# A change to a kernel

A Trainium2 kernel in raw Bass. Each change is traced through the code before it is run; then its result is given, and at the end why.

## The inputs

From the reference program:

~~~python
kernel_name = 'mk_seq_preln_d1_jaxref_r4_6215c9'
~~~

The reference program's inputs, by name, type and shape:

~~~text
L0_attn_x: float32 [8, 1024, 256]
L0_attn_in_proj_w: float32 [1024, 256]
L0_attn_conv_w: float32 [512, 512, 4]
L0_attn_conv_b: float32 [512]
L0_attn_dt_w: float32 [512, 512]
L0_attn_dt_b: float32 [512]
L0_attn_A_log: float32 [512, 16]
L0_attn_D: float32 [512]
L0_attn_B_w: float32 [16, 512]
L0_attn_C_w: float32 [16, 512]
L0_attn_out_w: float32 [256, 512]
L0_ffn_gate_w: float32 [8, 256]
L0_ffn_w_gate: float32 [8, 256, 352]
L0_ffn_w_up: float32 [8, 256, 352]
L0_ffn_w_down: float32 [8, 352, 256]
L0_ffn_sw_gate: float32 [256, 352]
L0_ffn_sw_up: float32 [256, 352]
L0_ffn_sw_down: float32 [352, 256]
L0_ffn_shared_gate_w: float32 [1, 256]
~~~

## The kernel

This version passes the check below. Parts that the changes do not touch are left out, as marked.

~~~python
from contextlib import ExitStack
import concourse.bass as bass
from concourse import mybir
F32 = mybir.dt.float32
F32R = mybir.dt.float32r
I32 = mybir.dt.int32
U32 = mybir.dt.uint32
ALU = mybir.AluOpType
ACT = mybir.ActivationFunctionType
AX = mybir.AxisListType
BATCH, SEQ, DM = 8, 1024, 256
DI, NS, TAPS = 512, 16, 4
EXPERTS, HID = 8, 352
TOK = BATCH * SEQ
P = 128
TC = 256
CHUNKS = TOK // TC
PER_SEQ = SEQ // TC
NT = TC // P
KM = DM // P
KD = DI // P
FFNS = EXPERTS + 1
HB = 3
HROWS = [P, P, HID - 2 * P]
UNITS = HB
PICKS = 2
TILE = TC
CAP = TOK + TILE
TILES = TOK * PICKS // TILE + EXPERTS
XG_ROWS = EXPERTS * CAP + TILE
OUT_ROWS = TOK + TILE
HALO = TAPS - 1
NEAR = 4
PIECES = NS // NEAR
THRING = 2 * HB
VRING = 8
RING = 4
# ... lines 38 to 49 stand in the diff
        self.pair, self.par = pair, par
        self.index = pair * 2 + par
    def plus(self, n):
        k = self.par + n
        return Chunk(self.pair + k // 2, k % 2)
    def fixed(self):
        return isinstance(self.index, int)
def wait(eng, sem, value):
    if not isinstance(value, int) or value > 0:
# ... lines 59 to 71 stand in the diff
            return ctx.enter_context(nc.sbuf_tensor(name, shape, dt))
        def sem(name):
            return ctx.enter_context(nc.semaphore(name))
        w_gu = sb("w_gu", [P, KM, 2 * HID])
        w_dn = sb("w_dn", [P, HB, DM])
# ... lines 77 to 79 left out
        w_bc = sb("w_bc", [P, KD, 2 * NS])
        w_out = sb("w_out", [P, KD, DM])
        w_rt = sb("w_rt", [P, KM, FFNS])
        ident = sb("ident", [P, P])
        diag_d = sb("diag_d", [P, KD, P])
        vec = sb("vec", [P, 3, KD])
# ... lines 86 to 100 left out
        mask = sb("mask", [P, 1])
        x_in = [sb(f"x_in{i}", [P, NT, DM]) for i in range(2)]
        p_st = sb("p_st", [P, NT, 6])
        p_mv = sb("p_mv", [P, NT, 2])
        p_var = sb("p_var", [P, NT])
        p_rstd = sb("p_rstd", [P, NT])
# ... lines 107 to 127 stand in the diff
        o_var = sb("o_var", [P, NT])
        o_rstd = sb("o_rstd", [P, NT])
# ... lines 130 to 146 left out
        picked = sb("picked", [P, PICKS, NT, EXPERTS])
        dest_f = sb("dest_f", [P, PICKS * NT])
        dest = [sb(f"dest{i}", [P, PICKS * NT], U32) for i in range(2)]
        token_i = sb("token_i", [P, NT], I32)
        token_f = sb("token_f", [P, NT])
# ... lines 152 to 162 stand in the diff
        tab = sb("tab", [P, 2, TILES], I32)
        tab_zero = sb("tab_zero", [P, EXPERTS], I32)
        parts = [("t_gu", KM, 2 * HID), ("t_dn", HB, DM), ("xt", NT, ROW), ("xtT", KM, TILE), ("yt", NT, DM)]
        assert max(2 * sum(k * n for _, k, n in parts), KD * (TAPS * DI + DM) + KM * DI) <= (VRING + RING + 2) * KD * TC
        late = room[:, :, :, :].rearrange("p r b t -> p (r b t)")
        views, at = {}, 0
        for name, k, n in parts:
            views[name] = []
# ... lines 171 to 176 stand in the diff
        raw_x = late[:, KD * TAPS * DI:KD * (TAPS * DI + DM)].rearrange("p (m i) -> p m i", m=KD)
        ids = [sb(f"ids{i}", [P, NT], U32) for i in range(2)]
        wts = [sb(f"wts{i}", [P, NT]) for i in range(2)]
        hid = sb("hid", [P, THRING, TC])
        up = sb("up", [P, 2, TC])
        banks = [ctx.enter_context(nc.psum_tensor(f"bank{i}", [P, 512], F32)) for i in range(8)]
        tr_bank, pr_bank, o_bank, v_bank = banks[0:2], banks[2:4], banks[4], banks[5:8]
# ... lines 184 to 195 left out
        low_done = sem("low_done")
        x_loaded = [sem(f"x_loaded{i}") for i in range(2)]
# ... lines 198 to 203 stand in the diff
        p_rstd_ready = sem("p_rstd_ready")
        xn_ready = sem("xn_ready")
        pr_ready = sem("pr_ready")
        halo_done = sem("halo_done")
        xn_low = sem("xn_low")
        evac = sem("evac")
# ... lines 210 to 215 stand in the diff
        v_mul = sem("v_mul")
        v_ready = sem("v_ready")
        clip_done = sem("clip_done")
# ... lines 219 to 231 stand in the diff
        xn2_ready = sem("xn2_ready")
        r_in_ready = sem("r_in_ready")
# ... lines 234 to 237 left out
        x1_stored = [sem(f"x1_stored{i}") for i in range(2)]
# ... lines 239 to 260 left out
        EARLY_LOADS, RAW_LOADS = 11, 2
        def v_slot(n, h):
# ... lines 263 to 271 stand in the diff
            body.start()
            c0 = Chunk(0, 0)
            body(c0, None, c0.plus(1), c0.plus(2))
            with body.eng.Fori(0, (CHUNKS - 4) // 2) as i:
                for c in (Chunk(i, 1), Chunk(i, 1).plus(1)):
# ... lines 277 to 296 left out
        def _(sp):
            def sp_wait(sem_, value):
                wait(sp, sem_, value)
                sp.sem_inc(sp_settled, 1)
            def load_x(c):
# ... lines 302 to 313 stand in the diff
                sp_wait(v_mul, c.index * NS + NEAR * (p - 1))
                src = b_scratch[c.par, NEAR * p:NEAR * (p + 1), :].rearrange("n t -> (n t)") \
# ... lines 316 to 321 stand in the diff
            class Body(Phases):
                eng = sp
                def start(self):
                    for i in range(2):
                        sp.sem_inc(x1_stored[i], 16)
                    load_x(Chunk(0, 0))
                    load_x(Chunk(0, 1))
                    sp.dma_start(raw_x, wx).then_inc(w_raw, 16)
                    sp.dma_start(raw_conv, wconv).then_inc(w_raw, 16)
                    sp.dma_start(vec[:, 0, :], conv_b).then_inc(w_early, 16)
                    sp.dma_start(vec[:, 1, :], dt_b).then_inc(w_early, 16)
                    sp.dma_start(vec[:, 2, :], d_skip).then_inc(w_early, 16)
                    sp.dma_start(a_raw[:, :, :], a_log).then_inc(w_early, 16)
                    sp.dma_start(w_dt[:, :, :], wdt).then_inc(w_early, 16)
                    sp.dma_start(w_bc[:, :, :], wbc).then_inc(w_early, 16)
                    sp.dma_start(raw_z, wz).then_inc(w_early, 16)
                    sp.dma_start(w_out[:, :, :], wout).then_inc(w_early, 16)
                    sp.dma_start(w_rt[:, :, :], wgate).then_inc(w_early, 16)
                    sp.dma_start(w_gu[:, :, :], wgu[EXPERTS, :, :, :]).then_inc(w_early, 16)
                    sp.dma_start(w_dn[:, :, :], wd[EXPERTS, :, :, :]).then_inc(w_early, 16)
# ... lines 342 to 358 stand in the diff
                    sp.wait_ge(tab_ready, 1)
                    for e in range(EXPERTS):
                        row = sp.value_load(tab_zero[0:1, e:e + 1], min_val=0, max_val=XG_ROWS - TILE)
                        sp.dma_start(xg_rows(row), zeros[:, :, :]).then_inc(zero_done, 16)
                    sp.wait_ge(zero_done, 16 * EXPERTS)
                    for i in range(2):
                        sp.wait_ge(scat_done[i], CHUNKS // 2 * PICKS * NT * 16 + 16)
                    self.load_tokens(Chunk(0, 0))
                def load_tokens(self, t):
                    row = sp.value_load(tab[0:1, 1, bass.ds(t.index, 1)], min_val=0, max_val=XG_ROWS - TILE)
                    sp_wait(o_ready, POST_USES * CHUNKS + t.index - 1)
                    sp_wait(ids_ready, t.index - 1)
                    sp.dma_start(xt[t.par], xg_rows(row)).then_inc(xt_loaded[t.par], 16)
                def tile(self, t, last):
                    e = sp.value_load(tab[0:1, 0, bass.ds(t.index, 1)], min_val=0, max_val=EXPERTS)
                    sp_wait(gu_ready, (counted(t).index - 1) * UNITS)
# ... lines 375 to 378 left out
                    sp_wait(dn_ready, counted(t).index + HEAD)
# ... lines 380 to 384 left out
            for i in range(2):
                sp.wait_ge(sent[i], 16 * NT * (TILES // 2))
        @block.tensor
        def _(pe):
            mm = nc.tensor.matmul
            def transposes(bank, tiles):
                for n, tile in enumerate(tiles):
                    last = nc.tensor.transpose(bank[:, n * P:(n + 1) * P], tile, ident[:, :])
# ... lines 393 to 403 stand in the diff
                        pe.wait_ge(xn_low, c.index + 1)
                    for n, (t, b) in enumerate((t, b) for t in range(TAPS) for b in range(KM)):
                        last = mm(pr_bank[1 - half][:, j * TC:(j + 1) * TC], w_conv[w_part][:, t, b, col:col + P],
                                  xnT[x_part][:, b, t:t + TC], start=(n == 0 and (x_part, w_part) == PASSES[0]),
                                  stop=(n == TAPS * KM - 1 and (x_part, w_part) == PASSES[-1]))
                if j == 1:
                    last.then_inc(pr_ready, 1)
            def proj_dt(c, half):
                pe.wait_ge(evac, c.index * EVACS + 3)
                for j in range(2):
# ... lines 414 to 454 stand in the diff
                for k in range(NT):
                    for b in range(KD):
                        last = mm(o_bank[:, k * DM:(k + 1) * DM], yT[:, b, k * P:(k + 1) * P], w_out[:, b, :],
                                  start=(b == 0), stop=(b == KD - 1))
                last.then_inc(o_ready, 1)
            def post_norm(c):
                pe.wait_ge(xn2_ready, c.index * NT + NT)
                pe.wait_ge(o_free, c.index * POST_USES + 3 + HEAD)
                transposes(o_bank, [xn2[c.par][:, k, b * P:(b + 1) * P] for b in range(KM) for k in range(NT)]) \
                    .then_inc(o_ready, 1)
            def post_route(c):
                pe.wait_ge(o_free, c.index * POST_USES + 4 + HEAD)
# ... lines 467 to 502 left out
            def tile_transpose(t):
                pe.wait_ge(xt_loaded[t.par], t.pair * 16 + 16)
                pe.wait_ge(o_free, CHUNKS * POST_USES + t.index + HEAD)
                transposes(o_bank, [xt[t.par][:, k, b * P:(b + 1) * P] for b in range(KM) for k in range(NT)]) \
                    .then_inc(o_ready, 1)
# ... lines 508 to 521 stand in the diff
                    pe.sem_inc(dn_ready, 1 + HEAD)
                    pe.wait_ge(w_raw, 16 * RAW_LOADS)
# ... lines 524 to 534 left out
                    proj_norm(Chunk(0, 0))
                    for slot in range(NS):
                        project(Chunk(0, 0), slot)
                    proj_norm(Chunk(0, 1))
# ... lines 539 to 546 stand in the diff
                        if post and slot == 3:
                            post_out(post)
# ... lines 549 to 565 left out
                def tile(self, t, last):
                    c = counted(t)
                    pe.wait_ge(o_free, CHUNKS * POST_USES + t.index + 1 + HEAD)
                    pe.wait_ge(gu_loaded[t.par], t.pair * 16 + 16)
# ... lines 570 to 578 left out
                def tile_down(self, t):
                    pe.wait_ge(dn_loaded[t.par], t.pair * 16 + 16)
# ... lines 581 to 583 left out
        def _(act):
            af = nc.scalar.activation
            def decays(c, n):
                if n == 0:
                    act.wait_ge(dt_ready, c.index + 1)
                wait(act, half_ready, halves(c, n - RING + 1))
                for b in range(KD):
                    last = af(da[n % RING][:, b, :], dt[c.par][:, b, :], ACT.Exp, scale=neg_a[:, b, n:n + 1])
# ... lines 592 to 598 stand in the diff
                act.wait_ge(half_ready, halves(c, n + 1))
                src = v[n % VRING][:, :, TC - 1]
                if c.par:
                    if n == 0:
                        act.wait_ge(mask_done, c.pair + 1)
# ... lines 604 to 617 stand in the diff
                       bias=shift[:, k:k + 1]).then_inc(ready, 1)
            def norm_apply(c):
                act.wait_ge(p_rstd_ready, c.index * 2 + 2)
                normed(x_in[c.par], x_in[c.par], p_rstd, p_shift, xn_ready)
            def take_normed(c):
                act.wait_ge(pr_ready, c.index * PROJ_USES + 1)
# ... lines 624 to 626 left out
                else:
                    act.wait_ge(xn_low, c.index)
                    if c.par == 0:
                        act.wait_ge(mask_done, c.pair)
                    for part in xnT:
                        tail = part[:, :, TC:TC + HALO]
                        if c.par == 0:
                            af(part[:, :, 0:HALO], tail, ACT.Copy, scale=mask[:, 0:1]).then_inc(halo_done, 1)
                        else:
                            af(part[:, :, 0:HALO], tail, ACT.Copy).then_inc(halo_done, 1)
                    act.wait_ge(halo_done, c.index * 2)
                af(xnT[0][:, :, HALO:HALO + TC], pr_bank[0][:, :].rearrange("p (b t) -> p b t", b=KM), ACT.Copy) \
                    .then_inc(evac, 1)
            def project(c, slot):
                done = c.index * PROJ_USES
                if slot in (2, 4):
                    h = slot // 2 - 1
# ... lines 644 to 675 stand in the diff
                    act.wait_ge(o_ready, c.index * POST_USES + h + 1)
                    af(yT[:, 2 * h:2 * h + 2, :], o_bank[:, :].rearrange("p (b t) -> p b t", b=2), ACT.Copy) \
                        .then_inc(o_free, 1)
                if slot == 5:
                    act.wait_ge(o_rstd_ready, c.index * 2 + 2)
                    act.wait_ge(scat_done[c.par], c.pair * PICKS * NT * 16 + 16)
                    normed(xn2[c.par], x1[c.par], o_rstd, o_shift, xn2_ready)
                if slot == 6:
                    act.wait_ge(o_ready, c.index * POST_USES + 4)
                    af(xn2T[:, :, :], o_bank[:, :].rearrange("p (b t) -> p b t", b=KM), ACT.Copy).then_inc(o_free, 1)
                if slot == 9:
                    act.wait_ge(r_in_ready, c.index * 2 + 2)
                    af(r_exp[:, :, :], r_in[:, :, :], ACT.Exp).then_inc(r_exp_ready, 1)
            def gate(c, u, tiled):
# ... lines 690 to 693 left out
                af(hid[0:rows, hid_slot(c, u), :], bank[0:rows, 0:TC], ACT.Tanh, scale=0.5).then_inc(th_ready, 1)
                act.wait_ge(h_ready, c.index * UNITS + u + HEAD)
                af(up[0:rows, (c.par + u) % 2, :], bank[0:rows, TC:2 * TC], ACT.Copy).then_inc(up_ready, 1)
            class Body(Phases):
                eng = act
                def start(self):
                    act.sem_inc(up_ready, 1 + HEAD)
                    act.wait_ge(w_early, 16 * EARLY_LOADS)
                    af(a_exp[:, :, :], a_raw[:, :, :], ACT.Exp).then_inc(a_exp_done, 1)
                    for n in range(TAPS * KM):
# ... lines 704 to 706 left out
                        af(w_conv[0][:, n // KM, n % KM, :], banks[n][:, :], ACT.Copy).then_inc(comp_done, 1)
                    af(w_z[0][:, :, :], raw_z, ACT.Copy).then_inc(comp_done, 1)
# ... lines 709 to 719 left out
                def __call__(self, scan, post, proj, norm):
                    def ahead(n):
                        return (None, 0) if not scan else (scan, n) if n < NS else (proj, n - NS)
                    for slot in range(NS):
# ... lines 724 to 731 stand in the diff
                            project(proj, slot)
                        if norm and slot == 4:
                            norm_apply(norm)
                        if post:
                            for u in units_of(slot):
                                gate(post, u, False)
# ... lines 738 to 744 stand in the diff
                            decays(c, n)
                        if norm and slot == NS - 1:
# ... lines 747 to 749 left out
                def turned(self, t):
                    act.wait_ge(o_ready, CHUNKS * POST_USES + t.index + 1)
                    af(xtT[t.par], o_bank[:, :].rearrange("p (b t) -> p b t", b=KM), ACT.Copy).then_inc(o_free, 1)
# ... lines 753 to 763 left out
                def tile_out(self, t):
                    act.wait_ge(dn_ready, counted(t).index + 2 + HEAD)
                    if not (t.fixed() and t.pair == 0):
                        act.wait_ge(sent[t.par], t.pair * NT * 16)
                    act.wait_ge(ids_ready, t.index + 1)
                    for k in range(NT):
                        last = af(yt[t.par][:, k, :], dn_bank(True)[:, k * DM:(k + 1) * DM], ACT.Copy,
                                  scale=wts[t.par][:, k:k + 1])
                    last.then_inc(yt_ready, 1)
                    act.wait_ge(yt_ready, t.index + 1)
                    act.sem_inc(mix_done, 1)
# ... lines 775 to 798 stand in the diff
                    .then_inc(done, 1)
                pool.wait_ge(done, c.index * 2 + 1)
                nc.gpsimd.tensor_tensor(out=shift[:, :], in0=neg[:, :], in1=out[:, :], op=ALU.mult) \
                    .then_inc(done, 1)
            def scatter(c, n):
                pool.wait_ge(dest_ready, c.index * 2 + n + 1)
                pool.sem_inc(pool_settled, 1)
# ... lines 806 to 810 left out
            def hidden(c, u):
# ... lines 812 to 814 left out
                block_ = hid[0:rows, hid_slot(c, u), :]
                nc.gpsimd.tensor_tensor(out=block_, in0=block_, in1=up[0:rows, (c.par + u) % 2, :], op=ALU.mult) \
                    .then_inc(h_ready, 1)
            class Body(Phases):
                eng = pool
                def start(self):
# ... lines 821 to 853 left out
                        .then_inc(a_max_done, 1)
                    for n in range(MUL_LEAD):
# ... lines 856 to 868 stand in the diff
                            rstd(p_rstd, p_var, p_neg, p_shift, p_var_ready, p_rstd_ready, norm)
# ... lines 870 to 876 left out
                def before_tiles(self):
                    for i in range(2):
                        pool.wait_ge(x1_stored[i], 16 * (CHUNKS // 2) + 16)
# ... lines 880 to 902 left out
        def _(dve):
# ... lines 904 to 906 left out
            class Steps:
                def __init__(self, sem_, per, c):
                    self.sem, self.per, self.c, self.k = sem_, per, c, 0
                def did(self, ins):
                    self.k += 1
                    ins.then_inc(self.sem, 1)
                def sync(self):
                    dve.wait_ge(self.sem, self.c.index * self.per + self.k)
            def stats(c, src, st, mv, var, neg, step, ready, done):
                wait(dve, done, c.index * 2)
# ... lines 917 to 925 left out
            def norm_stats(c):
                dve.wait_ge(x_loaded[c.par], c.pair * 16 + 16)
                wait(dve, xn_ready, c.index * NT)
                stats(c, x_in[c.par], p_st, p_mv, p_var, p_neg, Steps(norm_step, NORM_STEPS, c), p_var_ready, p_rstd_ready)
            def low_normed(c):
                dve.wait_ge(evac, c.index * EVACS + 1)
                vec_e.tensor_tensor(out=xnT[1][:, :, HALO:HALO + TC],
# ... lines 933 to 945 stand in the diff
                vec_e.scalar_tensor_tensor(out=g, in0=g, scalar=1.0, in1=pr_bank[k][:, :], op0=ALU.add,
                                           op1=ALU.mult).then_inc(zs_done, 1)
            def scans(c, n, flag):
                with dve.If(flag > 0):
                    dve.wait_ge(da_ready, c.index * NS + n + 1)
                    vec_e.tensor_scalar_max(da[n % RING][:, :, :], da[n % RING][:, :, :], CLIP_EXP).then_inc(clip_done, 1)
# ... lines 952 to 1000 stand in the diff
                    dve.wait_ge(o_ready, c.index * POST_USES + 5)
                    vec_e.tensor_copy(lg[:, :, :], o_bank[:, 0:NT * FFNS].rearrange("p (k e) -> p k e", k=NT)) \
                        .then_inc(o_free, 1)
                    dve.wait_ge(o_free, c.index * POST_USES + 5 + HEAD)
# ... lines 1005 to 1010 left out
                    vec_e.tensor_scalar_mul(r_in[:, 1, :], lg[:, :, EXPERTS], -1.0).then_inc(r_in_ready, 1)
# ... lines 1012 to 1075 left out
            def tile_table():
                done = [0]
                def did(ins):
                    done[0] += 1
                    ins.then_inc(table_step, 1)
                    dve.wait_ge(table_step, done[0])
# ... lines 1082 to 1103 left out
            class Body(Phases):
                eng = dve
                def start(self):
# ... lines 1107 to 1141 left out
                    proj_dt(Chunk(0, 0))
                    proj_gate(Chunk(0, 0), 0)
                    proj_gate(Chunk(0, 0), 1)
                def __call__(self, scan, post, proj, norm):
# ... lines 1146 to 1165 stand in the diff
                        if norm and slot == 2:
                            norm_stats(norm)
# ... lines 1168 to 1174 left out
                def tile(self, t, last):
                    dve.wait_ge(xt_loaded[t.par], t.pair * 16 + 16)
                    if not (t.fixed() and t.pair == 0):
                        dve.wait_ge(sent[t.par], t.pair * NT * 16)
# ... lines 1179 to 1223 left out
~~~

## The check

Each version is built for the chip and then run in the instruction-level simulator with its race detector on. The run must end, and the outputs must be finite and agree with the reference within bounds. A version can fail by a data race, a semaphore race, a deadlock, NaN or inf, wrong values, a read of memory that it has not written, or a refusal by the build. The simulator fills memory that was never written with NaN and refuses most reads of bytes that still belong to an earlier tile.

## Change 1, to the kernel above

~~~diff
--- before.py
+++ after.py
@@ -38,12 +38,12 @@
 V_BANKS = 3
 MUL_LEAD, DECAY_LEAD = 5, 2
 PASSES = [(0, 0), (0, 1), (1, 0)]
-AIDED = range(12, 14)
+BY_POOL = [0, 2, 4, 6, 8, 10, 12]
 ROW = DM + 4
 ID_COL, W_COL = DM, DM + 1
 LN_EPS, STATE_EPS, DT_MIN, DT_MAX, CLIP = 1e-5, 1e-6, 1e-4, 1.0, 5.0
 CLIP_EXP = 0.006737946999085467
-EVACS, PROJ_USES, POST_USES = 8, 10, 6
+EVACS, PROJ_USES, POST_USES = 4, 8, 6
 HEAD = 1
 class Chunk:
     def __init__(self, pair, par):
@@ -59,13 +59,17 @@
         eng.wait_ge(sem, value)
 UNIT_SLOT = [11, 12, 13]
 DOWN_SLOT, MIX_SLOT = 14, 15
+def pool_products(n):
+    return sum(1 for m in BY_POOL if m < n)
+def dve_products(n):
+    return n - pool_products(n)
 def units_of(slot):
     return [u for u in range(UNITS) if UNIT_SLOT[u] == slot]
 def build(nc, x, wx, wconv, wz, wdt, wbc, wout, conv_b, dt_b, d_skip, a_log, wgate, wgu, wd, out):
     x_v = x.rearrange("(c k p) d -> c p k d", p=P, k=NT)
     out_v = out[0:TOK, :].rearrange("(c k p) d -> c p k d", p=P, k=NT)
     xg = nc.dram_tensor("x_by_expert", [XG_ROWS, ROW], F32, kind="Internal").ap()
-    b_scratch = nc.dram_tensor("b_scratch", [2, NS, TC], F32, kind="Internal").ap()
+    b_scratch = nc.dram_tensor("b_scratch", [2, 2 * NS, TC], F32, kind="Internal").ap()
     ctx = ExitStack()
     with ctx:
         def sb(name, shape, dt=F32):
@@ -107,21 +111,19 @@
         p_neg = sb("p_neg", [P, NT])
         p_shift = sb("p_shift", [P, NT])
         xnT = [sb(f"xnT{i}", [P, KM, HALO + TC], F32R) for i in range(2)]
-        uT = sb("uT", [P, KD, TC])
-        b_row = sb("b_row", [NS, TC])
-        dtu = [sb(f"dtu{i}", [P, KD, TC]) for i in range(2)]
+        uT = [sb(f"uT{i}", [P, KD, TC]) for i in range(2)]
+        b_row = sb("b_row", [2 * NS, TC])
+        dtu = sb("dtu", [P, KD, TC])
         zs = [sb(f"zs{i}", [P, NT, DI]) for i in range(2)]
-        c_tok = [sb(f"c_tok{i}", [P, NT, NS]) for i in range(2)]
-        acc = [sb(f"acc{i}", [P, NT, DI]) for i in range(2)]
+        y_tok = sb("y_tok", [P, NT, DI])
         b_all = [sb(f"b_all{i}", [P, NEAR, TC]) for i in range(2)]
+        c_all = [sb(f"c_all{i}", [P, NEAR, TC]) for i in range(PIECES)]
         room = sb("room", [P, VRING + RING + 2, KD, TC])
         v = [room[:, i, :, :] for i in range(VRING)]
         da = [room[:, VRING + i, :, :] for i in range(RING)]
         dt = [room[:, VRING + RING + i, :, :] for i in range(2)]
-        aid = [sb(f"aid{i}", [P, DI]) for i in range(2)]
         carry = sb("carry", [P, NS, KD])
         yT = sb("yT", [P, KD, TC])
-        x_res = sb("x_res", [P, NT, DM])
         x1 = [sb(f"x1_{i}", [P, NT, DM]) for i in range(2)]
         o_st = sb("o_st", [P, NT, 6])
         o_mv = sb("o_mv", [P, NT, 2])
@@ -152,11 +154,8 @@
         base = sb("base", [P, EXPERTS])
         first_row = sb("first_row", [P, EXPERTS])
         n_tok = sb("n_tok", [P, EXPERTS])
-        n_gt = sb("n_gt", [P, EXPERTS, TOK // TILE])
         n_tiles = sb("n_tiles", [P, EXPERTS])
         n_incl = sb("n_incl", [P, EXPERTS])
-        past = sb("past", [P, TILES, EXPERTS])
-        past_t = sb("past_t", [P, TILES, EXPERTS])
         t_exp = sb("t_exp", [P, TILES])
         t_used = sb("t_used", [P, TILES])
         t_row = sb("t_row", [P, TILES])
@@ -171,6 +170,10 @@
             for _ in range(2):
                 views[name].append(late[:, at:at + k * n].rearrange("p (k n) -> p k n", k=k))
                 at += k * n
+        spare = 2 * sum(k * n for _, k, n in parts)
+        n_gt = late[:, spare + 2 * TILES * EXPERTS:spare + 2 * TILES * EXPERTS + EXPERTS * (TOK // TILE)]             .rearrange("p (e t) -> p e t", e=EXPERTS)
+        past, past_t = (late[:, spare + i * TILES * EXPERTS:spare + (i + 1) * TILES * EXPERTS]
+                        .rearrange("p (t e) -> p t e", t=TILES) for i in range(2))
         t_gu, t_dn, xt, xtT, yt = (views[name] for name, _, _ in parts)
         raw_z = late[:, KD * (TAPS * DI + DM):KD * (TAPS * DI + DM) + KM * DI].rearrange("p (k i) -> p k i", k=KM)
         raw_conv = late[:, 0:KD * TAPS * DI].rearrange("p (m t j) -> p m t j", m=KD, t=TAPS)
@@ -198,6 +201,10 @@
         res_loaded = sem("res_loaded")
         b_written = sem("b_written")
         b_loaded = [sem(f"b_loaded{i}") for i in range(2)]
+        c_loaded = [sem(f"c_loaded{i}") for i in range(PIECES)]
+        pool_product = sem("pool_product")
+        dve_product = sem("dve_product")
+        dve_kept = sem("dve_kept")
         mask_done = sem("mask_done")
         norm_step = sem("norm_step")
         p_var_ready = sem("p_var_ready")
@@ -210,6 +217,7 @@
         b_ready = sem("b_ready")
         zt_ready = sem("zt_ready")
         zs_done = sem("zs_done")
+        sig_ready = sem("sig_ready")
         dt_ready = sem("dt_ready")
         dtu_ready = sem("dtu_ready")
         da_ready = sem("da_ready")
@@ -219,13 +227,9 @@
         half_ready = sem("half_ready")
         carry_done = sem("carry_done")
         tr_ready = sem("tr_ready")
-        taken = [sem(f"taken{i}") for i in range(NT)]
-        aid_ready = sem("aid_ready")
-        aid_added = sem("aid_added")
         y_ready = sem("y_ready")
         o_ready = sem("o_ready")
         o_free = sem("o_free")
-        x1_ready = sem("x1_ready")
         post_step = sem("post_step")
         o_var_ready = sem("o_var_ready")
         o_rstd_ready = sem("o_rstd_ready")
@@ -263,9 +267,14 @@
             return v_bank[(2 * n + h) % V_BANKS]
         def halves(c, n):
             return (c.index * NS + n) * 2
-        def bank_free(c, n, h):
+        def products(c, n):
+            return c.index * len(BY_POOL) + pool_products(n), (c.index * dve_products(NS) + dve_products(n)) * 2
+        def before(c, n, h):
             k = 2 * n + h
-            return halves(c, 0) + (k - V_BANKS + 1 if k >= V_BANKS else min(k - 1, 0))
+            if k >= V_BANKS:
+                return c, (k - V_BANKS) // 2, (k - V_BANKS) % 2
+            last = [m for m in range(2 * NS) if m % V_BANKS == k][-1]
+            return c.plus(-1), last // 2, last % 2
         def hid_slot(c, u):
             return (u + c.par * UNITS) % THRING
         def run(body):
@@ -302,12 +311,14 @@
                 sp_wait(pr_ready, c.plus(-2).index * PROJ_USES + 1)
                 sp.dma_start(x_in[c.par][:, :, :], x_v[c.index, :, :, :]).then_inc(x_loaded[c.par], 16)
             def load_res(c):
-                sp_wait(x1_ready, c.index)
-                sp.dma_start(x_res[:, :, :], x_v[c.index, :, :, :]).then_inc(res_loaded, 16)
+                sp_wait(x1_stored[c.par], c.pair * 16 + 16)
+                sp.dma_start(x1[c.par][:, :, :], x_v[c.index, :, :, :]).then_inc(res_loaded, 16)
             def write_b(c):
                 sp_wait(b_ready, c.index + 1)
                 sp_wait(b_loaded[0], c.plus(-1).index * 32)
                 sp_wait(b_loaded[1], c.plus(-1).index * 32)
+                for p in range(PIECES):
+                    sp_wait(c_loaded[p], c.plus(-1).index * 16)
                 sp.dma_start(b_scratch[c.par, :, :], b_row[:, :]).then_inc(b_written, 16)
             def load_b(c, p):
                 sp_wait(b_written, c.index * 16 + 16)
@@ -316,6 +327,14 @@
                     .partition_broadcast(P)
                 sp.dma_start(b_all[p % 2][:, :, :].rearrange("p n t -> p (n t)"), src) \
                   .then_inc(b_loaded[p % 2], 16)
+            def load_c(c, p):
+                sp_wait(b_written, c.index * 16 + 16)
+                by_pool, by_dve = products(c.plus(-1), NEAR * (p + 1))
+                sp_wait(pool_product, by_pool)
+                sp_wait(dve_product, by_dve)
+                src = b_scratch[c.par, NS + NEAR * p:NS + NEAR * (p + 1), :].rearrange("n t -> (n t)") \
+                    .partition_broadcast(P)
+                sp.dma_start(c_all[p][:, :, :].rearrange("p n t -> p (n t)"), src).then_inc(c_loaded[p], 16)
             def store(c):
                 sp_wait(mix_done, c.index + 1 + HEAD)
                 sp.dma_start(out_v[c.index, :, :, :], x1[c.par][:, :, :]).then_inc(x1_stored[c.par], 16)
@@ -342,17 +361,22 @@
                     write_b(Chunk(0, 0))
                     load_b(Chunk(0, 0), 0)
                     load_b(Chunk(0, 0), 1)
+                    for p in range(PIECES - 1):
+                        load_c(Chunk(0, 0), p)
                 def __call__(self, scan, post, proj, norm):
                     if norm:
                         load_x(norm)
                     if scan:
+                        load_c(scan, PIECES - 1)
                         load_b(scan, 2)
+                        load_b(scan, 3)
                         load_res(scan)
-                        load_b(scan, 3)
                     if proj:
                         write_b(proj)
                         load_b(proj, 0)
                         load_b(proj, 1)
+                        for p in range(PIECES - 1):
+                            load_c(proj, p)
                     if post:
                         store(post)
                 def before_tiles(self):
@@ -393,11 +417,12 @@
                 return last
             def proj_norm(c):
                 pe.wait_ge(xn_ready, c.index * NT + NT)
-                wait(pe, evac, c.index * EVACS - 1)
+                wait(pe, zs_done, c.index * NT - 1)
                 transposes(pr_bank[0], [x_in[c.par][:, k, b * P:(b + 1) * P] for b in range(KM) for k in range(NT)]) \
                     .then_inc(pr_ready, 1)
             def proj_conv(c, half, j):
                 pe.wait_ge(evac, c.index * EVACS + 1)
+                wait(pe, zs_done, c.index * NT)
                 col = (2 * half + j) * P
                 for x_part, w_part in PASSES:
                     if x_part:
@@ -414,41 +439,46 @@
                     col = (2 * half + j) * P
                     for b in range(KD):
                         last = mm(pr_bank[1 - half][:, j * TC:(j + 1) * TC], w_dt[:, b, col:col + P],
-                                  uT[:, b, :], start=(b == 0), stop=(b == KD - 1))
+                                  uT[c.par][:, b, :], start=(b == 0), stop=(b == KD - 1))
                 last.then_inc(pr_ready, 1)
             def proj_bc(c):
-                pe.wait_ge(evac, c.index * EVACS + 4)
+                pe.wait_ge(dt_ready, c.index * 2 + 1)
                 for b in range(KD):
-                    mm(pr_bank[1][0:NS, 0:TC], w_bc[:, b, 0:NS], uT[:, b, :], start=(b == 0), stop=(b == KD - 1))
-                for k in range(NT):
-                    for b in range(KD):
-                        last = mm(pr_bank[1][:, TC + k * NS:TC + (k + 1) * NS], uT[:, b, k * P:(k + 1) * P],
-                                  w_bc[:, b, NS:2 * NS], start=(b == 0), stop=(b == KD - 1))
+                    last = mm(pr_bank[1][0:2 * NS, 0:TC], w_bc[:, b, :], uT[c.par][:, b, :], start=(b == 0),
+                              stop=(b == KD - 1))
                 last.then_inc(pr_ready, 1)
             def proj_z(c, k):
-                pe.wait_ge(evac, c.index * EVACS + 5 + k)
+                if k == 0:
+                    pe.wait_ge(dt_ready, c.index * 2 + 2)
+                else:
+                    pe.wait_ge(evac, (c.index + 1) * EVACS)
                 for n, (b, (x_part, w_part)) in enumerate((b, q) for b in range(KM) for q in PASSES):
                     last = mm(pr_bank[k][:, :], xnT[x_part][:, b, HALO + k * P:HALO + (k + 1) * P],
                               w_z[w_part][:, b, :], start=(n == 0), stop=(n == KM * len(PASSES) - 1))
                 last.then_inc(pr_ready, 1)
-            def proj_skip(c, k):
-                pe.wait_ge(zs_done, c.index * NT + k + 1)
-                for b in range(KD):
-                    last = mm(pr_bank[k][:, b * P:(b + 1) * P], uT[:, b, k * P:(k + 1) * P], diag_d[:, b, :],
-                              start=True, stop=True)
-                last.then_inc(pr_ready, 1)
+            def skip(c):
+                wait(pe, y_ready, c.index * NT)
+                for k in range(NT):
+                    for b in range(KD):
+                        mm(tr_bank[k][:, b * P:(b + 1) * P], uT[c.par][:, b, k * P:(k + 1) * P], diag_d[:, b, :],
+                           start=(b == 0), stop=False, skip_group_check=True)
             def state_transpose(c, n):
-                pe.wait_ge(half_ready, halves(c, n + 1))
+                by_pool, by_dve = products(c, n + 1)
+                if n in BY_POOL:
+                    pe.wait_ge(pool_product, by_pool)
+                else:
+                    pe.wait_ge(dve_product, by_dve)
                 for k in range(NT):
-                    wait(pe, taken[k], c.index * NS + n)
-                    transposes(tr_bank[k], [v[n % VRING][:, b, k * P:(k + 1) * P] for b in range(KD)]) \
-                        .then_inc(tr_ready, 1)
+                    for b in range(KD):
+                        last = mm(tr_bank[k][:, b * P:(b + 1) * P], v[n % VRING][:, b, k * P:(k + 1) * P], ident[:, :],
+                                  is_transpose=True, start=False, stop=(n == NS - 1), skip_group_check=True)
+                last.then_inc(tr_ready, 1)
             def post_y(c, h):
-                pe.wait_ge(y_ready, c.index + 1)
+                pe.wait_ge(y_ready, c.index * NT + NT)
                 wait(pe, o_free, c.index * POST_USES + h + HEAD)
                 if h == 0:
                     pe.wait_ge(mix_done, c.index + HEAD)
-                transposes(o_bank, [acc[c.par][:, k, b * P:(b + 1) * P]
+                transposes(o_bank, [y_tok[:, k, b * P:(b + 1) * P]
                                     for b in (2 * h, 2 * h + 1) for k in range(NT)]).then_inc(o_ready, 1)
             def post_out(c):
                 pe.wait_ge(o_free, c.index * POST_USES + 2 + HEAD)
@@ -508,14 +538,12 @@
             def project(c, slot):
                 if slot < 4:
                     proj_conv(c, slot // 2, slot % 2)
-                if slot in (5, 6):
-                    proj_dt(c, slot - 5)
+                if slot in (4, 5):
+                    proj_dt(c, slot - 4)
                 if slot == 8:
                     proj_bc(c)
                 if slot in (9, 10):
                     proj_z(c, slot - 9)
-                if slot in (13, 14):
-                    proj_skip(c, slot - 13)
             class Body(Phases):
                 eng = pe
                 def start(self):
@@ -539,8 +567,12 @@
                 def __call__(self, scan, post, proj, norm):
                     for slot in range(NS):
                         if slot == 0 and post:
+                            state_transpose(post, NS - 2)
                             state_transpose(post, NS - 1)
-                        if slot > 0 and scan:
+                        if slot == 2 and scan:
+                            skip(scan)
+                        if slot > 0 and slot % 2 == 0 and scan:
+                            state_transpose(scan, slot - 2)
                             state_transpose(scan, slot - 1)
                         if post and slot in (1, 2):
                             post_y(post, slot - 1)
@@ -592,7 +624,11 @@
                 last.then_inc(da_ready, 1)
             def add_eps(c, n, h):
                 act.wait_ge(v_mul, c.index * NS + n + 1)
-                wait(act, half_ready, bank_free(c, n, h))
+                c_, n_, h_ = before(c, n, h)
+                if n_ in BY_POOL:
+                    wait(act, half_ready, halves(c_, n_) + h_ + 1)
+                elif not (c.fixed() and c.index == 0 and c_ is not c):
+                    act.wait_ge(dve_kept, products(c_, n_)[1] + h_ + 1)
                 af(v_slot(n, h)[:, :], v[n % VRING][:, 2 * h:2 * h + 2, :].rearrange("p b t -> p (b t)"), ACT.Identity,
                    bias=eps_col[:, 0:1]).then_inc(v_ready, 1)
             def keep_last(c, n):
@@ -604,14 +640,6 @@
                     af(carry[:, n, :], src, ACT.Copy, scale=mask[:, 0:1]).then_inc(carry_done, 1)
                 else:
                     af(carry[:, n, :], src, ACT.Copy).then_inc(carry_done, 1)
-            def aid_product(c, n):
-                i = n - AIDED[0]
-                act.wait_ge(tr_ready, c.index * NS * NT + NT * n + NT)
-                wait(act, aid_added, c.index * len(AIDED) + i - 1)
-                af(aid[i % 2][:, :], tr_bank[1][:, :], ACT.Copy, scale=c_tok[c.par][:, 1, n:n + 1]) \
-                    .then_inc(taken[1], 1)
-                act.wait_ge(taken[1], c.index * NS + n + 1)
-                act.sem_inc(aid_ready, 1)
             def normed(dst, src, scale, shift, ready):
                 for k in range(NT):
                     af(dst[:, k, 0:DM], src[:, k, :], ACT.Identity, scale=scale[:, k:k + 1],
@@ -644,32 +672,28 @@
                     act.wait_ge(pr_ready, done + 2 + h)
                     for j in range(2):
                         b = 2 * h + j
-                        last = af(uT[:, b, :], pr_bank[1 - h][:, j * TC:(j + 1) * TC], ACT.Identity,
+                        last = af(uT[c.par][:, b, :], pr_bank[1 - h][:, j * TC:(j + 1) * TC], ACT.Identity,
                                   bias=vec[:, 0, b:b + 1])
                     last.then_inc(evac, 1)
-                if slot == 7:
+                if slot == 6:
                     for h in range(2):
                         act.wait_ge(pr_ready, done + 4 + h)
                         for j in range(2):
                             b = 2 * h + j
-                            last = af(dt[c.par][:, b, :], pr_bank[1 - h][:, j * TC:(j + 1) * TC], ACT.Sigmoid,
-                                      bias=vec[:, 1, b:b + 1])
-                        last.then_inc(evac, 1)
+                            block_ = pr_bank[1 - h][:, j * TC:(j + 1) * TC]
+                            last = af(block_, block_, ACT.Sigmoid, bias=vec[:, 1, b:b + 1])
+                        last.then_inc(sig_ready, 1)
                 if slot == 8:
                     act.wait_ge(pr_ready, done + 6)
                     wait(act, b_written, c.index * 16)
-                    af(b_row[:, :], pr_bank[1][0:NS, 0:TC], ACT.Copy).then_inc(b_ready, 1)
-                    af(c_tok[c.par][:, :, :], pr_bank[1][:, TC:TC + NT * NS].rearrange("p (k n) -> p k n", k=NT),
-                       ACT.Copy).then_inc(evac, 1)
+                    af(b_row[:, :], pr_bank[1][0:2 * NS, 0:TC], ACT.Copy).then_inc(evac, 1)
+                    act.wait_ge(evac, (c.index + 1) * EVACS)
+                    act.sem_inc(b_ready, 1)
                 if slot in (9, 10):
                     k = slot - 9
                     act.wait_ge(pr_ready, done + 7 + k)
-                    wait(act, y_ready, c.index - 1)
+                    wait(act, y_ready, c.index * NT - NT)
                     af(zs[c.par][:, k, :], pr_bank[k][:, :], ACT.Tanh, scale=0.5).then_inc(zt_ready, 1)
-                if slot in (14, 15):
-                    k = slot - 14
-                    act.wait_ge(pr_ready, done + 9 + k)
-                    af(acc[c.par][:, k, :], pr_bank[k][:, :], ACT.Copy).then_inc(evac, 1)
             def finish(c, slot):
                 if slot in (1, 2):
                     h = slot - 1
@@ -724,8 +748,6 @@
                         c, n = ahead(slot + 1)
                         if c:
                             add_eps(c, n, 1)
-                        if scan and slot - 1 in AIDED:
-                            aid_product(scan, slot - 1)
                         if post:
                             finish(post, slot)
                         if proj:
@@ -738,7 +760,7 @@
                         c, n = ahead(slot + 2)
                         if c:
                             add_eps(c, n, 0)
-                        if scan:
+                        if scan and slot in BY_POOL:
                             keep_last(scan, slot)
                         c, n = ahead(slot + DECAY_LEAD)
                         if c:
@@ -775,24 +797,29 @@
             run(Body())
         @block.gpsimd
         def _(pool):
+            def dt_times_u(c):
+                pool.wait_ge(dt_ready, c.index * 2 + 2)
+                wait(pool, v_mul, c.index * NS)
+                nc.gpsimd.tensor_tensor(out=dtu[:, :, :], in0=dt[c.par][:, :, :], in1=uT[c.par][:, :, :],
+                                        op=ALU.mult).then_inc(dtu_ready, 1)
+                pool.wait_ge(dtu_ready, c.index + 1)
+            def c_times_state(c, n):
+                pool.wait_ge(half_ready, halves(c, n + 1))
+                pool.wait_ge(carry_done, products(c, n + 1)[0])
+                pool.wait_ge(c_loaded[n // NEAR], c.index * 16 + 16)
+                row = c_all[n // NEAR][:, n % NEAR:n % NEAR + 1, :].to_broadcast([P, KD, TC])
+                s = v[n % VRING][:, :, :]
+                nc.gpsimd.tensor_tensor(out=s, in0=s, in1=row, op=ALU.mult).then_inc(pool_product, 1)
             def b_times_dtu(c, n):
                 piece = n // NEAR
                 if n == 0:
-                    pool.wait_ge(dtu_ready, c.index + 1)
+                    dt_times_u(c)
                 if n % NEAR == 0:
                     pool.wait_ge(b_loaded[piece % 2], (c.index * 2 + piece // 2 + 1) * 16)
-                wait(pool, tr_ready, c.index * NS * NT + NT * (n - VRING + 1))
-                wait(pool, carry_done, c.index * NS + n - VRING + 1)
+                wait(pool, tr_ready, c.index * NS + n - VRING + 1)
                 row = b_all[piece % 2][:, n % NEAR:n % NEAR + 1, :].to_broadcast([P, KD, TC])
-                nc.gpsimd.tensor_tensor(out=v[n % VRING][:, :, :], in0=dtu[c.par][:, :, :], in1=row, op=ALU.mult) \
+                nc.gpsimd.tensor_tensor(out=v[n % VRING][:, :, :], in0=dtu[:, :, :], in1=row, op=ALU.mult) \
                     .then_inc(v_mul, 1)
-            def aid_sum(c, n):
-                i = n - AIDED[0]
-                pool.wait_ge(aid_ready, c.index * len(AIDED) + i + 1)
-                pool.wait_ge(taken[1], c.index * NS + n)
-                wait(pool, aid_added, c.index * len(AIDED) + i)
-                a = acc[c.par][:, 1, :]
-                nc.gpsimd.tensor_tensor(out=a, in0=a, in1=aid[i % 2][:, :], op=ALU.add).then_inc(aid_added, 1)
             def rstd(out, var, neg, shift, ready, done, c):
                 pool.wait_ge(ready, c.index + 1)
                 nc.gpsimd.tensor_tensor(out=out[:, :], in0=var[:, :], in1=neg_half[:, :], op=ALU.pow) \
@@ -856,13 +883,13 @@
                         b_times_dtu(Chunk(0, 0), n)
                 def __call__(self, scan, post, proj, norm):
                     for slot in range(NS):
+                        if scan and slot - 1 in BY_POOL:
+                            c_times_state(scan, slot - 1)
                         n = slot + MUL_LEAD
                         if scan and n < NS:
                             b_times_dtu(scan, n)
                         if scan and proj and n >= NS:
                             b_times_dtu(proj, n - NS)
-                        if scan and slot - 1 in AIDED:
-                            aid_sum(scan, slot - 1)
                         if post and slot == 4:
                             rstd(o_rstd, o_var, o_neg, o_shift, o_var_ready, o_rstd_ready, post)
                         if norm and slot == 2:
@@ -933,13 +960,12 @@
                                     in0=pr_bank[0][:, :].rearrange("p (b t) -> p b t", b=KM),
                                     in1=xnT[0][:, :, HALO:HALO + TC], op=ALU.subtract).then_inc(xn_low, 1)
             def proj_dt(c):
-                dve.wait_ge(evac, c.index * EVACS + 5)
-                d = dt[c.par][:, :, :]
-                vec_e.tensor_scalar(out=d, in0=d, scalar1=DT_MIN, scalar2=DT_MAX, op0=ALU.max, op1=ALU.min) \
-                    .then_inc(dt_ready, 1)
-                dve.wait_ge(dt_ready, c.index + 1)
-                vec_e.tensor_tensor(out=dtu[c.par][:, :, :], in0=d, in1=uT[:, :, :], op=ALU.mult) \
-                    .then_inc(dtu_ready, 1)
+                for h in range(2):
+                    dve.wait_ge(sig_ready, c.index * 2 + h + 1)
+                    vec_e.tensor_scalar(out=dt[c.par][:, 2 * h:2 * h + 2, :],
+                                        in0=pr_bank[1 - h][:, :].rearrange("p (j t) -> p j t", j=2),
+                                        scalar1=DT_MIN, scalar2=DT_MAX, op0=ALU.max, op1=ALU.min) \
+                        .then_inc(dt_ready, 1)
             def proj_gate(c, k):
                 dve.wait_ge(zt_ready, c.index * NT + k + 1)
                 g = zs[c.par][:, k, :]
@@ -952,49 +978,50 @@
                     dve.wait_ge(clip_done, c.index * NS + n + 1)
                     settle()
                 dve.wait_ge(da_ready, c.index * NS + n + 1)
-                wait(dve, carry_done, c.plus(-1).index * NS + n + 1)
+                by_pool, by_dve = products(c.plus(-1), n + 1)
+                if n in BY_POOL:
+                    wait(dve, carry_done, by_pool)
+                else:
+                    wait(dve, dve_kept, by_dve)
                 for h in range(2):
                     dve.wait_ge(v_ready, halves(c, n) + h + 1)
                     for j in range(2):
                         b = 2 * h + j
                         init = 0.0 if c.fixed() and c.index == 0 else carry[:, n, b:b + 1]
-                        s = v[n % VRING][:, b, :]
-                        last = vec_e.tensor_tensor_scan(s, da[n % RING][:, b, :], v_slot(n, h)[:, j * TC:(j + 1) * TC],
-                                                        init, ALU.mult, ALU.add)
+                        p = v_slot(n, h)[:, j * TC:(j + 1) * TC]
+                        s = v[n % VRING][:, b, :] if n in BY_POOL else p
+                        last = vec_e.tensor_tensor_scan(s, da[n % RING][:, b, :], p, init, ALU.mult, ALU.add)
                     last.then_inc(half_ready, 1)
             def c_times_state(c, n):
+                dve.wait_ge(c_loaded[n // NEAR], c.index * 16 + 16)
+                row = c_all[n // NEAR][:, n % NEAR:n % NEAR + 1, :].to_broadcast([P, 2, TC])
+                for h in range(2):
+                    dve.wait_ge(half_ready, halves(c, n) + h + 1)
+                    vec_e.tensor_tensor(out=v[n % VRING][:, 2 * h:2 * h + 2, :],
+                                        in0=v_slot(n, h)[:, :].rearrange("p (j t) -> p j t", j=2), in1=row,
+                                        op=ALU.mult).then_inc(dve_product, 1)
+                    last = v_slot(n, h)[:, :].rearrange("p (j t) -> p j t", j=2)[:, :, TC - 1]
+                    kept = carry[:, n, 2 * h:2 * h + 2]
+                    if c.par:
+                        vec_e.tensor_scalar(out=kept, in0=last, scalar1=mask[:, 0:1], scalar2=None, op0=ALU.mult)                             .then_inc(dve_kept, 1)
+                    else:
+                        vec_e.tensor_copy(kept, last).then_inc(dve_kept, 1)
+            def post_gate(c):
+                dve.wait_ge(tr_ready, (c.index + 1) * NS)
+                dve.wait_ge(zs_done, (c.index + 1) * NT)
                 for k in range(NT):
-                    if k == 1 and n in AIDED:
-                        continue
-                    if n == 0:
-                        dve.wait_ge(evac, c.index * EVACS + 8)
-                    dve.wait_ge(tr_ready, c.index * NS * NT + NT * n + k + 1)
-                    if k == 1 and AIDED and n == AIDED[-1] + 1:
-                        dve.wait_ge(aid_added, (c.index + 1) * len(AIDED))
-                    if n > 0:
-                        dve.wait_ge(taken[k], c.index * NS + n)
-                    a = acc[c.par][:, k, :]
-                    vec_e.scalar_tensor_tensor(out=a, in0=tr_bank[k][:, :], scalar=c_tok[c.par][:, k, n:n + 1],
-                                               in1=a, op0=ALU.mult, op1=ALU.add).then_inc(taken[k], 1)
-            def post_gate(c):
-                for k in range(NT):
-                    dve.wait_ge(taken[k], (c.index + 1) * NS)
-                dve.wait_ge(zs_done, (c.index + 1) * NT)
-                a = acc[c.par][:, :, :]
-                vec_e.scalar_tensor_tensor(out=a, in0=a, scalar=0.5, in1=zs[c.par][:, :, :], op0=ALU.mult,
-                                           op1=ALU.mult).then_inc(y_ready, 1)
+                    vec_e.scalar_tensor_tensor(out=y_tok[:, k, :], in0=tr_bank[k][:, :], scalar=0.5,
+                                               in1=zs[c.par][:, k, :], op0=ALU.mult, op1=ALU.mult) \
+                        .then_inc(y_ready, 1)
             def finish(c, slot, step):
                 if slot == 0:
                     post_gate(c)
                 if slot == 4:
                     dve.wait_ge(o_ready, c.index * POST_USES + 3)
                     dve.wait_ge(res_loaded, c.index * 16 + 16)
-                    dve.wait_ge(x1_stored[c.par], c.pair * 16 + 16)
                     r = x1[c.par][:, :, :].rearrange("p k d -> p (k d)")
-                    step.did(vec_e.tensor_tensor(out=r, in0=o_bank[:, :], in1=x_res[:, :, :]
-                                                 .rearrange("p k d -> p (k d)"), op=ALU.add))
+                    step.did(vec_e.tensor_tensor(out=r, in0=o_bank[:, :], in1=r, op=ALU.add))
                     step.sync()
-                    dve.sem_inc(x1_ready, 1)
                     dve.sem_inc(o_free, 1)
                     stats(c, x1[c.par], o_st, o_mv, o_var, o_neg, step, o_var_ready, o_rstd_ready)
                 if slot == 8:
@@ -1146,20 +1173,20 @@
                     step = Steps(post_step, POST_STEPS, post) if post else None
                     for slot in range(NS):
                         if slot == 2 and scan and not scan.par:
-                            wait(dve, carry_done, scan.index * NS)
+                            by_pool, by_dve = products(scan, 0)
+                            wait(dve, carry_done, by_pool)
+                            wait(dve, dve_kept, by_dve)
                             vec_e.tensor_scalar(out=mask[:, :], in0=mask[:, :], scalar1=-1.0, scalar2=1.0,
                                                 op0=ALU.mult, op1=ALU.add).then_inc(mask_done, 1)
                         if scan:
                             scans(scan, slot, self.flag)
                         if slot == 0 and proj:
                             low_normed(proj)
-                        if slot == 0 and post:
-                            c_times_state(post, NS - 1)
-                        if slot > 0 and scan:
-                            c_times_state(scan, slot - 1)
+                        if scan and slot not in BY_POOL:
+                            c_times_state(scan, slot)
                         if post:
                             finish(post, slot, step)
-                        if proj and slot == 8:
+                        if proj and slot == 7:
                             proj_dt(proj)
                         if proj and slot in (12, 13):
                             proj_gate(proj, slot - 12)
~~~

### Trace

1. Hunks in order.
- Constants: `AIDED` becomes `BY_POOL` (7 entries); EVACS 4, PROJ_USES 8.
- Helpers `pool_products`, `dve_products`; `b_scratch` grows to [2, 32, 256].
- SBUF: `uT` doubled, `dtu` single, `b_row` [32, 256], new `y_tok` and `c_all[0..3]`; `c_tok`, `acc`, `aid`, `x_res` removed.
- `n_gt`, `past`, `past_t` become views of `late`.
- New semaphores `c_loaded`, `pool_product`, `dve_product`, `dve_kept`, `sig_ready`; `taken`, `aid_*`, `x1_ready` removed.
- `products` and `before` replace `bank_free`.
- SP: `load_res` targets `x1`; new `load_c`; `write_b` waits `c_loaded`.
- PE: new waits in the projections; `skip` and `state_transpose` accumulate in `tr_bank`; new schedule.
- ACT: `add_eps` waits, sigmoid in place in PSUM, `keep_last` only for pool states.
- Pool: `dt_times_u`, `c_times_state`.
- DVE: `proj_dt` from PSUM, scan in place in `v_bank`, new `c_times_state`, `post_gate`, mask waits.

2. Space. Per partition, added: `uT` 4096, `y_tok` 4096, `c_all` 16384, total 24576. Removed: one `dtu` 4096, `acc` 8192, `aid` 4096, `x_res` 2048, `c_tok` 256, `n_gt` 1024, `past` and `past_t` 4608, total 24320. Net growth is 256 bytes, and the total cannot be formed. Views: parts are 1408+768+520+512+512 = 3720, so `spare` = 7440. TILES = 72, the views end at 7440+1152+256 = 8848 elements, within 14336 and clear of the tile views. Their order against the scans lies in `tile_table`, which is left out.

3. Counts per chunk. `evac`: `take_normed` 1, `uT` 2, `b_row` 1 = 4. `pr_ready`: norm 1, conv 2, dt 2, bc 1, z 2 = 8. `tr_ready`: once per state, 16, matching `(c.index + 1) * NS`. `y_ready` is now 2 per chunk, and the waits use `c.index * NT + NT` and `c.index * NT - NT`. `dve_products(16)` = 9, doubled 18. All agree.

4. `dt_ready`. The old `proj_dt` on DVE had one `.then_inc(dt_ready, 1)` per chunk. The new one increments inside `for h in range(2)`, so 2 per chunk. The PE waits use `c.index * 2 + 1` and `+ 2`, and Pool uses `c.index * 2 + 2`. The printed ACT `decays` lies outside every hunk and still reads `act.wait_ge(dt_ready, c.index + 1)`, followed by `af(da[...][:, b, :], dt[c.par][:, b, :], ACT.Exp, ...)` for b = 0..3. Is the wait still sufficient?
- Chunk 0: the wait is 1, met by h = 0, which writes `dt[0][:, 0:2]` only. Blocks 2 and 3 come from h = 1, value 2.
- Chunk 1: the wait is 2, already met by chunk 0.
- Chunk 31: the wait is 32 where 64 is needed.
The line itself no longer orders the read, so another edge is needed.

5. Other edges into `decays(c, 0)`. In the loop it runs at slot 14 (`ahead(14 + DECAY_LEAD)` gives `(proj, 0)`). At slot 9 ACT executes `act.wait_ge(pr_ready, done + 7 + k)` with k = 0. That value is raised by `proj_z(c, 0)`, which begins `pe.wait_ge(dt_ready, c.index * 2 + 2)`. Both `dt` halves therefore precede the matmul, the increment, and every ACT instruction after slot 9. At slot 14, `add_eps(proj, 0, 0)` also comes earlier and waits `v_mul`, which Pool raises after `dt_times_u` waited the full value. The loop is closed. For chunk 0 the ACT start, lines 709 to 719, is left out, so whether `project(c0, 9)` precedes `decays(c0, 0)` is not visible. The printed lines leave only the weak wait there.

6. Overwrite of `dt[c.par]`. DVE writes it at slot 7 after `sig_ready`, which ACT raises later than the chunk c−2 decays. DVE also waited `da_ready` for all those states, and Pool's read precedes `v_mul`, `v_ready` and the scans. Closed.

7. `pr_bank` reuse. `proj_norm(c)` waits `zs_done` 2c−1, the gate of bank 0 in chunk c−1. `proj_conv` waits 2c for bank 1, and `xn_low` ≥ c+1 for bank 0. `proj_bc` writes bank 1 after `dt_ready` 2c+1 (h = 0 reads bank 1). `proj_z(1)` waits `evac` 4c+4, the `b_row` copy. `proj_dt` waits `evac` 4c+3. The sigmoid writes fp32 to PSUM, and DVE reads it after `sig_ready`. Each bank has an edge.

8. `tr_bank` accumulation. `skip` sets `start` only at b = 0. The Trainium skill, "PSUM — Partial Sum Buffer", states that this clears the bits of the whole bank and that later unflagged matmuls overwrite where the bit is clear, so b = 1..3 overwrite and set their bits. The same page states that fp32 transposes set bits and that only 1- and 2-byte ones never accumulate. For `is_transpose=True, start=False` in fp32 adding, the Trainium skill does not say explicitly. Order: slot 0 finishes states 14 and 15 of `post`, DVE gates at slot 0 after `tr_ready`, and `skip(scan)` waits `y_ready` ≥ 2c. Slots 2 to 14 cover states 0 to 13. `y_tok` is rewritten after `tr_ready` of chunk c, which PE raises from matmuls issued after `post_y(c−1)`; matmuls complete in order.

9. `v_bank` rotation, k = 2n+h mod 3. For k = 0 the last user is m = 30 (15, 0); for k = 1, m = 31 (15, 1); for k = 2, m = 29 (14, 1). All are DVE states. `products(c−1, 15)[1]` = 18(c−1)+16, giving waits +17 and +18; state 14 gives +14+2 = 16. These match the increments. `Chunk(0,0).plus(-1)` has index −1 and is skipped. For k = 3, `before` gives state 0, waiting `half_ready`. For k = 5 it gives state 1, h = 0: `dve_kept` 1. ACT issues `add_eps(n+1, 1)` and `add_eps(n+2, 0)` at slot n, needing states (n, 0) and (n, 1), both produced at DVE slot n. No cycle forms. `dve_kept` rides on the second of two reads of the bank, and DVE runs strictly in order.

10. Pool product. `c_times_state(scan, 0)` waits `half_ready` 32c+2 and `carry_done` 7c+1, which is `keep_last(c, 0)`. `v` reuse waits `tr_ready` 16c+n−7: slot s needs the transpose of state s−3, issued by PE at slot ≤ s−1. The removed `carry_done` wait is covered through `pool_product`, and the DVE carry copy reads PSUM. `dtu` is rewritten after `v_mul` ≥ 16c.

11. `mask`. DVE's `kept` reads `mask` for odd chunks. The write at slot 2 of the even chunk has no direct wait before this read, but at n = 0 ACT waits `mask_done` in `keep_last`, and later `add_eps` increments `v_ready`. For state 1: `add_eps(1, 1)` and `add_eps(2, 0)` precede `keep_last(0)` in slot 0, so `v_ready` for state 1 does not carry that wait of `keep_last`. Other paths must. DVE waits many times on its own later increments (`half_ready`, `clip_done`) raised by instructions after the flip, and `dve.wait_ge(half_ready, ...)` directly precedes the read. In-order completion on DVE closes it.

12. SP. `load_c(c, p)` waits for the products of states below 4(p+1) of chunk c−1; p = 3 is issued in the scan body and needs 7c and 18c, met at the end of the previous body. `load_res(c)` waits `x1_stored` 16·pair+16, the store of c−2, issued at the end of the previous body after `mix_done`. Scatter reads `xn2`, not `x1`, as far as printed. `write_b` waits every broadcast of chunk c−2 from the same half. DVE `c_times_state` has one PSUM input, which is legal.

13. Weighing. No printed line gives a certain fault. The riskiest access is `decays` reading `dt` under the stale `c.index + 1` wait; in the loop it is closed by `pe.wait_ge(dt_ready, c.index * 2 + 2)` in `proj_z` together with the slot-9 `pr_ready` wait, and for chunk 0 it rests on omitted lines. Next come accumulating transposes and the 256-byte growth. The forecast is a pass, with a data race on `dt` as the likeliest alternative.

Verdict before the run: it passes the check (chance of passing: 60 in 100).

### Result

The version passed the check.

## Why change 1 passed

A near version failed with a data race:

~~~text
RaceCondition: Single-core race (core 0)
WRITE(dtu) without proper synchronization with prior op READ(dtu) which is Pool instruction #55, but this WRITE is only synchronized with Pool instructions through #53.
Prior Instruction I-6091 :  PL TensorTensor wait:S[tr_ready]>=8 out=[dt.float32@room_set+7168:[[14336, 128], [1, 1024]]] in=[dt.float32@dtu_set:[[1024, 128], [1, 1024]], dt.float32@b_all1_set+768:[[1024, 128], [0, 4], [1, 256]]] op=AluOpType.mult  update:S[v_mul]++1
[cut]
~~~

From that version to this one:

~~~diff
--- before.py
+++ after.py
@@ -271,6 +271,9 @@
             return c.index * len(BY_POOL) + pool_products(n), (c.index * dve_products(NS) + dve_products(n)) * 2
         def before(c, n, h):
-            k = 2 * n + h - V_BANKS
-            return (c, k // 2, k % 2) if k >= 0 else (c.plus(-1), NS + k // 2, k % 2)
+            k = 2 * n + h
+            if k >= V_BANKS:
+                return c, (k - V_BANKS) // 2, (k - V_BANKS) % 2
+            last = [m for m in range(2 * NS) if m % V_BANKS == k][-1]
+            return c.plus(-1), last // 2, last % 2
         def hid_slot(c, u):
             return (u + c.par * UNITS) % THRING
@@ -797,4 +800,5 @@
             def dt_times_u(c):
                 pool.wait_ge(dt_ready, c.index * 2 + 2)
+                wait(pool, v_mul, c.index * NS)
                 nc.gpsimd.tensor_tensor(out=dtu[:, :, :], in0=dt[c.par][:, :, :], in1=uT[c.par][:, :, :],
                                         op=ALU.mult).then_inc(dtu_ready, 1)
~~~

The change makes `dtu` a single buffer. Pool rewrites it once per chunk in `dt_times_u`, and all 16 `b_times_dtu` products of the previous chunk read it. Pool issues `b_times_dtu(scan, 15)` at slot 10 and `dt_times_u(proj)` at slot 11.

The line that orders the two is `wait(pool, v_mul, c.index * NS)`. Each product raises `v_mul` on completion, so 16·c means every read of chunk c−1 has finished. For chunk 1 the value is 16.

The near version lacks that wait (its other difference, in `before`, changes only which earlier use of a `v_bank` bank `add_eps` waits for), and its message reports `WRITE(dtu)` unordered against `READ(dtu)`. The prior instruction, I-6091, waits `tr_ready>=8`, reads `b_all1_set+768` and writes `room_set+7168`. That is state 15 of chunk 0: 15−8+1 = 8, row 3×256 = 768, slot 7×1024 = 7168. The printed message does not show the writer; `dt_times_u` holds the only printed write of `dtu`.

The rule comes from the message: order on Pool's queue did not count as synchronization. The Trainium skill, "GPSIMD Engine Reference", says a core starts the next instruction once its own share is done, and warns of reads across cores. Here read and write use the same partitions, so harm on the chip is unclear and not run.

In the original kernel `dtu` had two copies by `c.par`, written on DVE.

The trace in hindsight. The forecast was right. Step 10 named the deciding line, "`dtu` is rewritten after `v_mul` ≥ 16c", but in one clause, and step 13 ranked the stale `dt_ready` wait above it.

Step 10 is right at "issued by PE at slot ≤ s−1". At slot s Pool's product n = s+5 waits for the transpose of state s−3; for odd s PE issues it at slot s−1, for even s at slot s−2, so the bound holds. Step 9 is false at "needing states (n, 0) and (n, 1), both produced at DVE slot n" where the chunk changes. At slot 14, `add_eps(proj, 0, 0)` has k = 0 and needs (15, 0), which DVE produces at slot 15; at slot 15, ACT needs (15, 1) and (14, 1). Its "No cycle forms" still holds, since from ACT `scans(scan, 15)` needs only `add_eps` and `decays` calls that ACT issues earlier.

Steps 2 and 5 rested on left-out lines, step 8 on undocumented fp32 transpose accumulation. The pass settles the space and, for the simulator alone, chunk 0's `dt` read and the accumulation.

To carry over. When a double buffer becomes single and the same engine, here Pool, both reads and rewrites it, check that a wait that covers the last read (here on `v_mul`, counted to the total of all earlier chunks) or an explicit drain comes before the rewrite.
